# A change to a kernel

A Trainium2 kernel in raw Bass. Each change is traced through the code before it is run; then its result is given, and at the end why.

## The inputs

From the reference program:

~~~python
kernel_name = 'mk_pixart_resid_d1_seqx_r4_7f76ab'
~~~

The reference program's inputs, by name, type and shape:

~~~text
x: float32 [32, 128, 512]
ctx_2048: float32 [32, 128, 512]
itok_B_779_1933: int32 [32]
L0_ffn_router_w: float32 [512, 8]
L0_ffn_gate_up_w: float32 [8, 512, 512]
L0_ffn_down_w: float32 [8, 256, 512]
L0_ffn_shared_gate_w: float32 [512, 256]
L0_ffn_shared_up_w: float32 [512, 256]
L0_ffn_shared_down_w: float32 [256, 512]
~~~

## The kernel

This version passes the check below. Parts that the changes do not touch are left out, as marked.

~~~python
from contextlib import ExitStack
import numpy as np
import concourse.bass as bass
# ... lines 4 to 9 stand in the diff
ACT = mybir.ActivationFunctionType
AX = mybir.AxisListType
P = 128
B, ROWS, L = 32, 128, 512
H, DH = 8, 16
SETS, HS = 2, 4
KT = L // P
# ... lines 17 to 24 left out
STACK = len(Q_PART) * DH
SLOT = 32
LN_EPS = 1e-5
SCALE = 1.0 / (64 ** 0.5 * float(np.log(20)))
T = B * ROWS
D = L
E, F = 8, 256
TOP = 2
DC = D // P
FC = F // P
TILES = T * TOP // P + E - 1
def live(n, count=B):
    return 0 <= n < count if isinstance(n, int) else True
def run_steps(eng, step, first, lo, hi, last, ring=2):
    for b in range(first, lo):
        step(b, b % ring)
    with eng.Fori(0, (hi - lo) // ring) as i:
        b = eng.snap(i * ring + lo)
        for k in range(ring):
            step(b + k, (lo + k) % ring)
    for b in range(hi, last + 1):
        step(b, b % ring)
# ... lines 47 to 51 left out
def wait_apart(nc, dve, semaphore, value, mark, slot=1):
    dve.wait_ge(semaphore, value)
# ... lines 54 to 56 left out
def drain_ring(eng, sems, count, inc=16):
# ... lines 58 to 61 left out
def attention(nc, x, ctx_in, lengths, x2_dram, keep):
# ... lines 63 to 66 left out
    with ExitStack() as ctx:
        sb = lambda name, shape, dt: ctx.enter_context(nc.sbuf_tensor(name, shape, dt))
        ps = lambda name, shape, dt: ctx.enter_context(nc.psum_tensor(name, shape, dt))
        sem = lambda name: ctx.enter_context(nc.semaphore(name))
# ... lines 71 to 102 left out
        ident = keep["ident"]
# ... lines 104 to 106 left out
        turn_ps = ps("turn_ps", [P, L], F32)
# ... lines 108 to 147 left out
        def _(sp):
# ... lines 149 to 190 left out
            def load_parts(t, p):
# ... lines 192 to 196 left out
                sp.dma_start(rden_rows[:, p], at(rden_dram, t).rearrange("h (o f) -> h o f", o=1)
                             .broadcast_to([H, DH, L])).then_inc(parts_loaded[p], 16)
# ... lines 199 to 201 left out
            def clear_rows(t):
                if isinstance(t, int) and t == 0:
# ... lines 204 to 210 stand in the diff
                if live(b + 1):
                    load_stack(b + 1, 1 - p, 1)
# ... lines 213 to 233 left out
                for dst, src in loads.get(b, ()) if isinstance(b, int) else ():
                    sp.dma_start(dst, src).then_inc(keep["weights_loaded"], 16)
# ... lines 236 to 239 left out
        def _(pool):
            nc.gpsimd.memset(ident[:, :], 0.0).then_inc(consts, 1)
# ... lines 242 to 248 left out
            def split(t, p, src, slot, rest, hi_count, done):
# ... lines 250 to 252 left out
                nc.gpsimd.tensor_tensor(second, src[:, p], first, ALU.subtract).then_inc(split_steps, 1)
                if live(t - 1):
                    pool.wait_ge(done, t)
                nc.gpsimd.tensor_tensor(rest[:, :], src[:, p], first, ALU.subtract).then_inc(split_steps, 1)
                pool.wait_ge(split_steps, n + 2)
                nc.gpsimd.tensor_tensor(third, rest[:, :], second, ALU.subtract).then_inc(done, 1)
            def split_max(t, p, s):
                n = 2 * t + s
                value = neg_max[:, p, HS * KT * s:HS * KT * (s + 1)]
# ... lines 262 to 290 left out
        def _(dve):
# ... lines 292 to 297 left out
            nc.vector.tensor_scalar(len_scale[:, :], len_ln[:, :], SCALE, None, ALU.mult).then_inc(len_ready, 1)
# ... lines 299 to 314 left out
            def norm_scale(t, p):
                dve.wait_ge(rstd_ready, t + 1)
                col = len_scale[:, t:t + 1] if isinstance(t, int) else len_scale[:, bass.ds(t, 1)]
                nc.vector.tensor_tensor(q_scale[:, :], rstd[:, :], col, ALU.mult).then_inc(norm_steps, 1)
            def norm_apply(t, p):
# ... lines 320 to 322 left out
                nc.vector.tensor_scalar(q_norm[:, p], x_in[:, p], moments[:, 0:1], q_scale[:, :],
                                        ALU.subtract, ALU.mult).then_inc(q_normed, 1)
# ... lines 325 to 327 left out
            def invert(t, p):
# ... lines 329 to 331 left out
                nc.vector.reciprocal(rden[:, p], den[:, p]).then_inc(rden_ready, 1)
# ... lines 333 to 336 left out
            def max_first(t, p, s):
                if not (isinstance(t, int) and t == 0):
                    dve.wait_ge(nm_turned, 2 * t + s - 1)
                dve.wait_ge(max_done, PAIRS * t + PAIRS // 2 * (s + 1))
                nc.vector.tensor_copy(nm_split[:, s, 0], neg_max[:, p, HS * KT * s:HS * KT * (s + 1)])\
# ... lines 342 to 347 stand in the diff
                for i in range(PAIRS):
                    if live(b + 1):
                        row_max(b + 1, 1 - p, i)
                    if live(b + 1) and i % (PAIRS // 2) == PAIRS // 2 - 1:
# ... lines 352 to 360 stand in the diff
            nc.scalar.activation(len_ln[:, :], len_f[:, :], ACT.Ln).then_inc(len_ready, 1)
            def copy_v(t, p):
# ... lines 363 to 367 left out
                nc.scalar.activation(v_t[:, p, :, :, 0:DH], turn_ps[:, :].rearrange(
                    "k (t d h) -> k t h d", t=KT, h=H), ACT.Copy).then_inc(v_copied, 1)
# ... lines 370 to 381 left out
            def copy_o(t, p, s):
# ... lines 383 to 385 left out
                nc.scalar.activation(o_sb[:, p, s], o_ps[:, :], ACT.Copy).then_inc(o_copied, 1)
# ... lines 387 to 406 left out
        def _(pe):
# ... lines 408 to 412 left out
            def turn_v(t, p):
                turn_free(t, 2 * t)
                pe.wait_ge(ctx_loaded[p], landed(t, p))
                for k in range(KT):
                    last = nc.tensor.transpose(turn_ps[:, k * P:(k + 1) * P], ctx_sb[:, p, k * P:(k + 1) * P],
# ... lines 418 to 426 left out
            def scores_for_max(t, p, h, pair):
# ... lines 428 to 432 left out
                for c in range(2):
                    q0 = (2 * pair + c) * P
                    last = nc.tensor.matmul(smax_ps[:, i % 2, c], stack[0:STACK, p, 0, h, q0:q0 + P],
# ... lines 436 to 448 left out
            def attend(t, p, s, g, half):
# ... lines 450 to 457 left out
                for j in range(HS):
                    last = nc.tensor.matmul(o_ps[SLOT * j:SLOT * (j + 1), cols], v_t[:, p, g, HS * s + j, :],
# ... lines 460 to 462 left out
                if half == 1:
                    last.then_inc(pv_done, 1)
# ... lines 465 to 484 left out
                            turn_v(b + 1, 1 - p)
# ... lines 486 to 493 stand in the diff
        sem = lambda name: ctx.enter_context(nc.semaphore(name))
        x2_in = sb("r_x2_in", [P, RING, D], F32)
        xn = sb("r_xn", [P, 2, D], F32)
        xt = sb("r_xt", [P, 2, DC, P], F32)
# ... lines 498 to 502 left out
        rstd = sb("r_rstd", [P, 1], F32)
# ... lines 504 to 515 stand in the diff
        xt_copied = sem("r_xt_copied")
# ... lines 517 to 523 left out
        def _(sp):
            def step(t, p):
# ... lines 526 to 528 left out
                if isinstance(t, int) and 4 <= t < 4 + E:
                    sp.dma_start(keep["down"][:, t - 4], down_w[t - 4].rearrange("(c p) n -> p c n", p=P))\
                        .then_inc(down_loaded, 16)
            run_steps(sp, step, 0, 12, 32, 31, RING)
            sp.wait_ge(down_loaded, 16 * E)
# ... lines 534 to 547 stand in the diff
            def norm_moments(t):
                wait_apart(nc, dve, steps, 3 * t + 1, mark)
                nc.vector.bn_aggr(moments[:, :], stats[:, :]).then_inc(steps, 1)
            def norm_var(t):
                dve.wait_ge(steps, 3 * t + 2)
                nc.vector.tensor_scalar(var_eps[:, :], moments[:, 1:2], LN_EPS, None, ALU.add).then_inc(steps, 1)
            def norm_apply(t, p):
# ... lines 555 to 557 left out
                nc.vector.tensor_scalar(xn[:, p % 2], x2_in[:, p],
                                        moments[:, 0:1], rstd[:, :], ALU.subtract, ALU.mult).then_inc(normed, 1)
# ... lines 560 to 571 left out
            def step(b, p):
# ... lines 573 to 583 left out
                if old:
# ... lines 585 to 593 stand in the diff
                    act.wait_ge(logits_done, t - 1)
                nc.scalar.activation(xt[:, p], turn_ps[:, p].rearrange("k (c t) -> k c t", c=DC), ACT.Copy)\
                    .then_inc(xt_copied, 1)
            def keep_xn(t, p):
                nc.scalar.activation(keep["xn"][:, column(t), :], xn[:, p:p + 1], ACT.Copy).then_inc(xn_kept, 1)
            def copy_logits(t, p):
                act.wait_ge(logits_done, t + 1)
                if live(t - 2):
                    act.wait_ge(top_steps, 2 * (t - 1))
# ... lines 603 to 613 stand in the diff
                pe.wait_ge(normed, t + 1)
                if live(t - 2):
                    pe.wait_ge(xt_copied, t - 1)
                for c in range(DC):
                    last = nc.tensor.transpose(turn_ps[:, p, c * P:(c + 1) * P], xn[:, p, c * P:(c + 1) * P],
                                               keep["ident"][:, :])
                last.then_inc(turned, 1)
            def router(t, p):
                if isinstance(t, int) and t == 0:
                    pe.wait_ge(keep["weights_loaded"], keep["weights_count"])
                pe.wait_ge(xt_copied, t + 1)
                if live(t - 2):
                    pe.wait_ge(logits_copied, t - 1)
                for c in range(DC):
# ... lines 628 to 633 stand in the diff
                if live(b - 1):
                    router(b - 1, 1 - p)
            run_steps(pe, step, 0, 4, 32, 32)
EARLY = 18
PLAN_END = 5
class SharedExpert:
    def __init__(self, nc, ctx, name, tile_of, count, keep):
        sb = lambda part, shape: ctx.enter_context(nc.sbuf_tensor(f"{name}_{part}", shape, F32))
        ps = lambda part, shape: ctx.enter_context(nc.psum_tensor(f"{name}_{part}", shape, F32))
# ... lines 643 to 650 stand in the diff
        self.ht_ps = ps("ht_ps", [P, 2, 512])
        self.down_ps = ps("down_ps", [P, 2, D])
# ... lines 653 to 658 stand in the diff
        self.hid_turned = sem("hid_turned")
# ... lines 660 to 664 left out
    def scalar_step(self, act, j, p):
        if live(j, self.count):
            self.silu(act, j, p)
        if live(j + 1, self.count):
            self.copy_xt(act, j + 1)
        if live(j + 2, self.count):
            self.place_x(j + 2)
# ... lines 672 to 689 stand in the diff
        if live(j - 1):
# ... lines 691 to 700 stand in the diff
        if live(j + 1, self.count):
# ... lines 702 to 704 left out
        if live(j - 1, self.count):
            self.down(pe, j - 1, 1 - p)
        if live(j, self.count):
            self.turn_hidden(pe, j, p)
# ... lines 709 to 715 stand in the diff
        last.then_inc(self.turned, 1)
    def gate_up(self, pe, j, p):
# ... lines 718 to 726 stand in the diff
        if live(j - 2):
# ... lines 728 to 734 stand in the diff
        if live(j - 2):
            pe.wait_ge(self.acc_done, j - 1)
        for c in range(FC):
            last = self.nc.tensor.matmul(self.down_ps[:, p], self.hid_t[:, c], self.keep["shared_down"][:, c],
                                         start=(c == 0), stop=(c == FC - 1))
        last.then_inc(self.down_done, 1)
def dispatch(nc, x2_dram, acc_dram, keep):
# ... lines 742 to 744 left out
    xn = keep["xn"]
    rows_dram = keep["rows_dram"]
    with ExitStack() as ctx:
        sb = lambda name, shape, dt: ctx.enter_context(nc.sbuf_tensor(name, shape, dt))
        ps = lambda name, shape, dt: ctx.enter_context(nc.psum_tensor(name, shape, dt))
        sem = lambda name: ctx.enter_context(nc.semaphore(name))
# ... lines 751 to 756 left out
        ones = sb("p_ones", [P, P], BF16)
        before = sb("p_before", [P, P], BF16)
        chosen = sb("p_chosen", [P, TOP, B, E], BF16)
        either = sb("p_either", [P, B, E], BF16)
        count = sb("p_count", [P, B, E], F32)
        pos = sb("p_pos", [P, TOP, B], F32)
        over = sb("p_over", [P, E, MAXT], BF16)
        tiles = sb("p_tiles", [P, E], F32)
        ends = sb("p_ends", [P, 2, E], F32)
# ... lines 766 to 771 stand in the diff
        upto, place = (scaled[:, SLOTS - 1, k].rearrange("p (a b e) -> p a b e", a=2, b=B) for k in range(TOP))
# ... lines 773 to 779 left out
        row_scaled = sem("s_row_scaled")
        scattered = [sem(f"s_scattered{k}") for k in range(SLOTS)]
        tile_of = lambda j: j + EARLY - PLAN_END if isinstance(j, int) and j < PLAN_END else j - PLAN_END
        shared = SharedExpert(nc, ctx, "s", tile_of, EARLY, keep)
        block = ctx.enter_context(nc.Block())
        @block.sync
        def _(sp):
            def load(j, p):
                if isinstance(j, int) and RING <= j < RING + PLAN_END:
                    sp.wait_ge(acc_written, 16 * (j - RING + 1))
                elif live(j - RING):
                    sp.wait_ge(shared.acc_done, j - RING + 1)
                sp.dma_start(x2[:, p], at(x2_dram, tile_of(j))).then_inc(x2_loaded[p], 16)
            def write(j, p):
                sp.wait_ge(shared.acc_done, j + 1)
# ... lines 795 to 805 left out
        def _(pool):
            nc.gpsimd.iota(iota_e[:, :], pattern=[[1, E]], base=0, channel_multiplier=0).then_inc(iotas, 1)
            nc.gpsimd.iota(iota_k[:, :], pattern=[[P, MAXT]], base=0, channel_multiplier=0).then_inc(iotas, 1)
            nc.gpsimd.iota(iota_t[:, :], pattern=[[1, TILES]], base=0, channel_multiplier=0).then_inc(iotas, 1)
            nc.gpsimd.memset(ones[:, :], 1.0).then_inc(masks, 1)
# ... lines 811 to 814 left out
            for t in range(B):
                pool.wait_ge(row_scaled, TOP * (t + 1))
# ... lines 817 to 823 left out
        def _(dve):
            V = nc.vector
            done = [0]
            def then(instruction):
                done[0] += 1
                instruction.then_inc(chain, 1)
                dve.wait_ge(chain, done[0])
# ... lines 831 to 867 left out
            def plan_places(now):
                then(V.tensor_tensor(place[:, 0], upto[:, now], count[:, :, :], ALU.subtract))
                then(V.tensor_tensor(place[:, 1], place[:, 0], starts[:, :, :].broadcast_to([P, B, E]), ALU.add))
                then(V.tensor_tensor(place[:, 0], place[:, 1], plan_ps[:, 0].rearrange("p (b e) -> p b e", b=B),
                                     ALU.add))
            def plan_pick(k):
                then(V.tensor_tensor(upto[:, k], chosen[:, k], place[:, 0], ALU.mult))
                then(V.tensor_reduce(pos[:, k], upto[:, k], AX.X, ALU.add))
                then(V.tensor_copy(keep["place"][:, :, k], pos[:, k]))
            def plan_owners(cur):
# ... lines 878 to 884 stand in the diff
                    dve.wait_ge(prob_done, 1)
                if not (isinstance(n, int) and n == 0):
                    dve.wait_ge(scattered[slot], 16 * TOP * n)
# ... lines 888 to 894 stand in the diff
                if isinstance(j, int) and j < PLAN_END:
                    total = x2[:, p:p + 1]
                else:
                    dve.wait_ge(row_scaled, TOP * (j - PLAN_END + 1))
                    total = xn[:, column(tile_of(j)), :]
# ... lines 900 to 907 stand in the diff
                step(b, p)
# ... lines 909 to 914 stand in the diff
            now = plan_running_counts()
# ... lines 916 to 920 left out
            for k in range(TOP):
# ... lines 922 to 927 stand in the diff
            nc.scalar.activation(keep["prob"][:, :, :], keep["top_val"][:, :, :], ACT.Sigmoid).then_inc(prob_done, 1)
            shared.scalar_start()
            run_steps(act, lambda j, p: shared.scalar_step(act, j, p), -1, 3, EARLY - 3, EARLY - 1)
        @block.tensor
        def _(pe):
            def rank():
# ... lines 934 to 937 left out
                nc.tensor.matmul(plan_ps[:, 1], ones[:, :], flags, start=True, stop=True).then_inc(ranked, 1)
# ... lines 939 to 941 left out
def experts(nc, y_dram, keep):
    RING = 4
    rows = keep["rows_dram"].rearrange("(i p) d -> i p d", p=P)
    N = TILES
    with ExitStack() as ctx:
        sb = lambda name, shape, dt: ctx.enter_context(nc.sbuf_tensor(name, shape, dt))
# ... lines 948 to 954 stand in the diff
        y = sb("e_y", [P, 2, D], F32)
        turn_ps = ps("e_turn_ps", [P, D], F32)
        gu_ps = ps("e_gu_ps", [P, 2, 2 * F], F32)
        ht_ps = ps("e_ht_ps", [P, 2, 512], F32)
        down_ps = ps("e_down_ps", [P, 2, D], F32)
# ... lines 960 to 965 stand in the diff
        hid_turned = sem("e_hid_turned")
        hid_copied = sem("e_hid_copied")
        down_done = sem("e_down_done")
        y_done = sem("e_y_done")
# ... lines 970 to 972 left out
        def _(sp):
            def step(i, p):
# ... lines 975 to 978 left out
                if live(i, N):
                    sp.wait_ge(y_done, i + 1)
                    sp.dma_start(at(y_dram, i), y[:, p % 2]).then_inc(y_written[p % 2], 16)
            run_steps(sp, step, -3, 4, N - 3, N - 1, RING)
            drain_ring(sp, y_written, N)
        @block.vector
        def _(dve):
            def hidden(t, p):
                dve.wait_ge(gated, t + 1)
# ... lines 988 to 993 stand in the diff
                    dve.wait_ge(down_done, t - 1)
                nc.vector.tensor_copy(hid_t[:, p], ht_ps[:, p, 0:F].rearrange("k (c t) -> k c t", c=FC))\
                    .then_inc(hid_copied, 1)
            def copy_y(t, p):
# ... lines 998 to 1030 stand in the diff
            def owner(t):
                return pe.value_load(keep["owner"][0:1, column(t)], min_val=0, max_val=E - 1)
# ... lines 1033 to 1039 stand in the diff
                last.then_inc(turned, 1)
            def gate_up(t, p):
                e = owner(t)
# ... lines 1043 to 1052 stand in the diff
                if live(t - 2, N):
                    pe.wait_ge(hid_copied, t - 1)
                for c in range(FC):
                    last = nc.tensor.transpose(ht_ps[:, p, c * P:(c + 1) * P], hid[:, p, c * P:(c + 1) * P],
                                               keep["ident"][:, :])
                last.then_inc(hid_turned, 1)
            def down(t, p):
                e = owner(t)
                pe.wait_ge(hid_copied, t + 1)
                if live(t - 2, N):
                    pe.wait_ge(y_done, t - 1)
                for c in range(FC):
                    last = nc.tensor.matmul(down_ps[:, p], hid_t[:, p, c],
                                            keep["down_flat"][:, bass.ds(e * (FC * D) + c * D, D)],
                                            start=(c == 0), stop=(c == FC - 1))
                last.then_inc(down_done, 1)
# ... lines 1069 to 1078 left out
def combine(nc, x2_dram, acc_dram, y_dram, out, keep):
    RING = 4
    Y_RING = 2 * RING
    LATE = B - EARLY
    total = keep["xn"]
    y_rows = y_dram.rearrange("i p d -> (i p) d")
    with ExitStack() as ctx:
        sb = lambda name, shape, dt: ctx.enter_context(nc.sbuf_tensor(name, shape, dt))
        sem = lambda name: ctx.enter_context(nc.semaphore(name))
# ... lines 1088 to 1095 left out
        shared = SharedExpert(nc, ctx, "c", lambda j: j + EARLY, LATE, keep)
        block = ctx.enter_context(nc.Block())
        @block.sync
        def _(sp):
            def load(j, p):
                if live(j - RING):
                    sp.wait_ge(shared.acc_done, j - RING + 1)
                sp.dma_start(x2[:, p], at(x2_dram, EARLY + j)).then_inc(x2_loaded[p], 16)
            def write(t):
                sp.wait_ge(out_done, t + 1)
                sp.dma_start(at(out, t), total[:, column(t), :]).then_inc(out_written, 16)
# ... lines 1107 to 1127 left out
        def _(dve):
            def accumulate(j, p):
                dve.wait_ge(shared.down_done, j + 1)
                dve.wait_ge(x2_loaded[p], landed(j, p, 16, RING))
                nc.vector.tensor_tensor(total[:, column(EARLY + j), :], x2[:, p:p + 1],
                                        shared.down_ps[:, p % 2:p % 2 + 1], ALU.add).then_inc(shared.acc_done, 1)
            def finish(t, p, late):
                dve.wait_ge(gathered[p], landed(t, p, 32, Y_RING))
                nc.vector.tensor_tensor(y[:, p, 0], y[:, p, 0], y[:, p, 1], ALU.add).then_inc(summed, 1)
                if late:
                    dve.wait_ge(shared.acc_done, t - EARLY + 1)
                dve.wait_ge(summed, t + 1)
# ... lines 1140 to 1152 stand in the diff
        @block.scalar
        def _(act):
            shared.scalar_start()
            run_steps(act, lambda j, p: shared.scalar_step(act, j, p), -1, 3, LATE - 3, LATE - 1)
# ... lines 1157 to 1159 left out
def program(nc, x, ctx_2048, itok_B_779_1933, router_w, gate_up_w, down_w, shared_gate_w, shared_up_w,
            shared_down_w, out):
    scr = lambda name, shape: nc.dram_tensor(name, shape, F32, kind="Internal").ap()
    x2_dram = scr("x2_dram", [B, P, D])
    acc_dram = scr("acc_dram", [PLAN_END, P, D])
# ... lines 1165 to 1188 stand in the diff
        attention(nc, x, ctx_2048, itok_B_779_1933, x2_dram, keep)
        keep["top_val"] = sb("top_val_all", [P, B, TOP], F32)
        keep["top_idx"] = sb("top_idx_all", [P, B, TOP], F32)
# ... lines 1192 to 1197 stand in the diff
            keep["down"] = down_flat[:, :].rearrange("p (e c n) -> p e c n", e=E, c=FC)
            route(nc, x2_dram, down_w, keep)
# ... lines 1200 to 1223 left out
~~~

## The check

Each version is built for the chip and then run in the instruction-level simulator with its race detector on. The run must end, and the outputs must be finite and agree with the reference within bounds. A version can fail by a data race, a semaphore race, a deadlock, NaN or inf, wrong values, a read of memory that it has not written, or a refusal by the build. The simulator fills memory that was never written with NaN and refuses most reads of bytes that still belong to an earlier tile.

## Change 1, to the kernel above

~~~diff
--- before.py
+++ after.py
@@ -4,6 +4,7 @@
 from concourse import mybir
 F32 = mybir.dt.float32
 BF16 = mybir.dt.bfloat16
+F16 = mybir.dt.float16
 I32 = mybir.dt.int32
 U32 = mybir.dt.uint32
 ALU = mybir.AluOpType
@@ -204,7 +205,7 @@
                     sp.wait_ge(consts, 6)
                 sp.dma_start(at(keep["rows_dram"].rearrange("(b r) d -> b r d", b=B), t), zeros[:, :])\
                     .then_inc(zeros_written, 16)
-            loads = {b: [] for b in (0, 1, 2, 3, 4, 29, 30, 31, 32)}
+            loads = {b: [] for b in (0, 1, 2, 3)}
             for n, load_of in enumerate(keep["weight_loads"]):
                 loads[list(loads)[n % len(loads)]].append(load_of)
             def step(b, p):
@@ -342,6 +343,11 @@
                     .then_inc(nm_first, 1)
             between = {0: (k_first, norm_stats), 1: (norm_moments, norm_var), 3: (norm_scale, norm_apply),
                        4: (q_first,)}
+            def weight_max(c):
+                dve.wait_ge(keep["weights_loaded"], keep["weights_count"])
+                chunk = chunk_32(keep["gate_up"], c)
+                nc.vector.tensor_reduce(keep["chunk_max"][:, column(c)], chunk, AX.X, ALU.max,
+                                        apply_absolute_value=True)
             def step(b, p):
                 if isinstance(b, int) and b == -1:
                     nc.vector.memset(stack[STACK:STACK + PARTS, :, 1, :, :], 1.0).then_inc(shift_ones, 1)
@@ -352,9 +358,16 @@
                         max_first(b + 1, 1 - p, i // (PAIRS // 2))
                     for part in between.get(i, ()) if live(b + 2) else ():
                         part(b + 2, p)
+                    if i == 9 and (not isinstance(b, int) or FIRST_MAX <= b < B):
+                        weight_max(b)
+                    if i > 9 and isinstance(b, int) and B - 3 <= b < B:
+                        n = 6 * (b - B + 3) + i - 10
+                        if n < FIRST_MAX + CHUNKS - B:
+                            weight_max(n if n < FIRST_MAX else B + n - FIRST_MAX)
                     if i == 12 and live(b - 1):
                         invert(b - 1, 1 - p)
-            run_steps(dve, step, -2, 3, 29, 32)
+            FIRST_MAX = 5
+            run_steps(dve, step, -2, FIRST_MAX, 29, 32)
         @block.scalar
         def _(act):
             act.wait_ge(len_ready, 1)
@@ -486,8 +499,21 @@
             run_steps(pe, step, -1, 1, 31, 32)
 def column(t):
     return slice(t, t + 1) if isinstance(t, int) else bass.ds(t, 1)
+EXPERTS = E + 1
+CHUNKS = EXPERTS * DC
+X_SCALE = 512.0
+W_TOP = 8192.0
+SCALE_STEPS = 17
+WHOLE = ((0, 0), (0, 1), (1, 0))
+def chunk_32(w, c):
+    return w[:, c * 2 * F:(c + 1) * 2 * F] if isinstance(c, int) else w[:, bass.ds(c * 2 * F, 2 * F)]
+def chunk_16(w, c, part):
+    at_ = c * 4 * F + part * 2 * F
+    return w[:, at_:at_ + 2 * F] if isinstance(c, int) else w[:, bass.ds(at_, 2 * F)]
 def route(nc, x2_dram, down_w, keep):
     RING = 4
+    w32 = keep["gate_up"]
+    w16 = keep["gate_up_16"]
     with ExitStack() as ctx:
         sb = lambda name, shape, dt: ctx.enter_context(nc.sbuf_tensor(name, shape, dt))
         ps = lambda name, shape, dt: ctx.enter_context(nc.psum_tensor(name, shape, dt))
@@ -504,12 +530,28 @@
         logits = sb("r_logits", [P, 2, E], F32)
         top_val = sb("r_top_val", [P, 2, 8], F32)
         top_idx = sb("r_top_idx", [P, 2, 8], U32)
+        ones = sb("r_ones", [P, P], F32)
+        col_max = sb("r_col_max", [P, EXPERTS], F32)
+        top_w = sb("r_top_w", [EXPERTS, 1], F32)
+        pow_tmp = sb("r_pow_tmp", [EXPERTS, 3], F32)
+        powers = sb("r_powers", [EXPERTS, 2], F32)
+        diagonal = sb("r_diagonal", [EXPERTS, 2, EXPERTS], F32)
+        chunk_scale = sb("r_chunk_scale", [P, EXPERTS, DC], F32)
+        staged = sb("r_staged", [P, 2, 2 * F], F32)
+        pause = sb("r_pause", [1, 4], F32)
+        scale_ps = ps("r_scale_ps", [P, 512], F32)
         turn_ps = ps("r_turn_ps", [P, 2, D], F32)
         logit_ps = ps("r_logit_ps", [P, 2, 512], F32)
         x2_loaded = [sem(f"x2_loaded{k}") for k in range(RING)]
         down_loaded = sem("down_loaded")
         steps = sem("r_norm_steps")
         power_ready = sem("r_power_ready")
+        pause_ready = sem("r_pause_ready")
+        scale_steps = sem("r_scale_steps")
+        scale_turned = sem("r_scale_turned")
+        staged_ready = sem("r_staged_ready")
+        high_ready = sem("r_high_ready")
+        low_ready = sem("r_low_ready")
         rstd_ready = sem("r_rstd_ready")
         normed = sem("r_normed")
         turned = sem("r_turned")
@@ -534,14 +576,53 @@
         @block.gpsimd
         def _(pool):
             nc.gpsimd.memset(power[:, :], -0.5).then_inc(power_ready, 1)
+            nc.gpsimd.memset(ones[:, :], 1.0).then_inc(power_ready, 1)
             pool.wait_ge(power_ready, 1)
+            def low_part(c, p):
+                pool.wait_ge(high_ready, c + 1)
+                nc.gpsimd.tensor_tensor(chunk_16(w16, c, 1), staged[:, p], chunk_16(w16, c, 0), ALU.subtract)\
+                    .then_inc(low_ready, 1)
             def step(t, p):
                 pool.wait_ge(steps, 3 * t + 3)
                 nc.gpsimd.tensor_tensor(rstd[:, :], var_eps[:, :], power[:, :], ALU.pow).then_inc(rstd_ready, 1)
-            run_steps(pool, step, 0, 0, 32, 31)
+                if live(t - 1):
+                    low_part(t - 1, 1 - p)
+            run_steps(pool, step, 0, 2, 32, 31)
+            for c in range(B - 1, CHUNKS):
+                low_part(c, c % 2)
         @block.vector
         def _(dve):
             nc.vector.memset(mark[:, :], 0.0)
+            nc.vector.memset(pause[:, :], 0.0).then_inc(pause_ready, 1)
+            done = [0]
+            def then(instruction):
+                done[0] += 1
+                instruction.then_inc(scale_steps, 1)
+                dve.wait_ge(scale_steps, done[0])
+            def power_of_two(out, value, tmp):
+                then(nc.vector.tensor_scalar(tmp[:, 0:1], value, float(2 ** 23 + 1), None, ALU.mult))
+                then(nc.vector.tensor_tensor(tmp[:, 1:2], tmp[:, 0:1], value, ALU.subtract))
+                then(nc.vector.tensor_tensor(out, tmp[:, 0:1], tmp[:, 1:2], ALU.subtract))
+            def scales():
+                V = nc.vector
+                then(V.tensor_reduce(col_max[:, :], keep["chunk_max"][:, :].rearrange("p (e c) -> p e c", c=DC),
+                                     AX.X, ALU.max))
+                dve.wait_ge(scale_turned, 1)
+                then(V.tensor_reduce(top_w[:, :], scale_ps[0:EXPERTS, 0:P], AX.X, ALU.max))
+                then(V.tensor_scalar(top_w[:, :], top_w[:, :], 1e-30, None, ALU.max))
+                then(V.reciprocal(powers[:, 1:2], top_w[:, :]))
+                power_of_two(powers[:, 0:1], powers[:, 1:2], pow_tmp)
+                then(V.reciprocal(pow_tmp[:, 2:3], powers[:, 0:1]))
+                power_of_two(powers[:, 1:2], pow_tmp[:, 2:3], pow_tmp)
+                then(V.tensor_scalar(powers[:, 0:1], powers[:, 0:1], W_TOP, None, ALU.mult))
+                then(V.tensor_scalar(powers[:, 1:2], powers[:, 1:2], 1.0 / (W_TOP * X_SCALE), None, ALU.mult))
+                for k in range(2):
+                    then(V.tensor_scalar(diagonal[:, k], keep["ident"][0:EXPERTS, 0:EXPERTS], powers[:, k:k + 1],
+                                         None, ALU.mult))
+                dve.wait_ge(scale_turned, 2)
+                then(V.tensor_copy(chunk_scale[:, :, :], scale_ps[:, 0:EXPERTS].rearrange("p (e o) -> p e o", o=1)
+                                   .broadcast_to([P, EXPERTS, DC])))
+                then(V.tensor_copy(keep["unscale"][:, :], scale_ps[:, EXPERTS:2 * EXPERTS]))
             def norm_stats(t, p):
                 dve.wait_ge(x2_loaded[p], landed(t, p, 16, RING))
                 nc.vector.bn_stats(stats[:, :], x2_in[:, p]).then_inc(steps, 1)
@@ -585,9 +666,21 @@
                     keep_top(b - 2, p % 2)
                 if new:
                     norm_apply(b + 1, (p + 1) % RING)
+            scales()
             run_steps(dve, step, -1, 3, 31, 33, RING)
         @block.scalar
         def _(act):
+            def scaled_chunk(c, p):
+                if live(c - 2, CHUNKS):
+                    act.wait_ge(low_ready, c - 1)
+                    nc.scalar.activation(pause[:, 1:2], pause[:, 0:1], ACT.Copy)
+                e_scale = chunk_scale[:, :, :].rearrange("p e c -> p (e c)")[:, column(c)]
+                nc.scalar.activation(staged[:, p], chunk_32(w32, c), ACT.Identity, scale=e_scale)\
+                    .then_inc(staged_ready, 1)
+            def high_part(c, p):
+                act.wait_ge(staged_ready, c + 1)
+                nc.scalar.activation(pause[:, 2:3], pause[:, 0:1], ACT.Copy)
+                nc.scalar.activation(chunk_16(w16, c, 0), staged[:, p], ACT.Copy).then_inc(high_ready, 1)
             def copy_xt(t, p):
                 act.wait_ge(turned, t + 1)
                 if live(t - 2):
@@ -603,11 +696,19 @@
                 nc.scalar.activation(logits[:, p], logit_ps[:, p, 0:E], ACT.Copy).then_inc(logits_copied, 1)
             def step(b, p):
                 if live(b):
+                    scaled_chunk(b, p)
                     copy_xt(b, p)
                     keep_xn(b, p)
                 if live(b - 1):
                     copy_logits(b - 1, 1 - p)
+                if live(b):
+                    high_part(b, p)
+            act.wait_ge(pause_ready, 1)
+            act.wait_ge(scale_steps, SCALE_STEPS)
             run_steps(act, step, 0, 4, 32, 32)
+            for c in range(B, CHUNKS):
+                scaled_chunk(c, c % 2)
+                high_part(c, c % 2)
         @block.tensor
         def _(pe):
             def turn(t, p):
@@ -628,6 +729,13 @@
                     last = nc.tensor.matmul(logit_ps[:, p, 0:E], xt[:, p, c], keep["router"][:, c],
                                             start=(c == 0), stop=(c == DC - 1))
                 last.then_inc(logits_done, 1)
+            pe.wait_ge(scale_steps, 1)
+            nc.tensor.transpose(scale_ps[0:EXPERTS, 0:P], col_max[:, :], keep["ident"][:, :]).then_inc(scale_turned, 1)
+            pe.wait_ge(scale_steps, SCALE_STEPS - 2)
+            pe.wait_ge(power_ready, 2)
+            nc.tensor.matmul(scale_ps[:, 0:2 * EXPERTS], ones[0:EXPERTS, :],
+                             diagonal[:, :, :].rearrange("q k e -> q (k e)"), start=True, stop=True)\
+                .then_inc(scale_turned, 1)
             def step(b, p):
                 if live(b):
                     turn(b, p)
@@ -643,8 +751,9 @@
         sem = lambda part: ctx.enter_context(nc.semaphore(f"{name}_{part}"))
         self.nc, self.tile_of, self.count, self.keep = nc, tile_of, count, keep
         self.x = sb("x", [P, 1, D])
-        self.xt = sb("xt", [P, DC, P])
-        self.hid = sb("hid", [P, 2, F])
+        self.xt = ctx.enter_context(nc.sbuf_tensor(f"{name}_xt", [P, 2, DC, P], F16))
+        self.hid = sb("hid", [P, F])
+        self.up = sb("up", [P, F])
         self.hid_t = sb("hid_t", [P, FC, P])
         self.turn_ps = ps("turn_ps", [P, D])
         self.gu_ps = ps("gu_ps", [P, 2, 2 * F])
@@ -653,6 +762,8 @@
         self.x_placed = sem("x_placed")
         self.turned = sem("turned")
         self.xt_copied = sem("xt_copied")
+        self.xt_low = sem("xt_low")
+        self.up_done = sem("up_done")
         self.gu_done = sem("gu_done")
         self.gated = sem("gated")
         self.hid_done = sem("hid_done")
@@ -672,18 +783,19 @@
         if live(j, self.count):
             self.copy_hidden(act, j, p)
     def place_x(self, j):
-        self.nc.scalar.activation(self.x[:, :, :], self.keep["xn"][:, column(self.tile_of(j)), :], ACT.Copy)\
-            .then_inc(self.x_placed, 1)
+        self.nc.scalar.activation(self.x[:, :, :], self.keep["xn"][:, column(self.tile_of(j)), :], ACT.Copy,
+                                  scale=X_SCALE).then_inc(self.x_placed, 1)
     def silu(self, act, j, p):
         act.wait_ge(self.gu_done, j + 1)
-        if live(j - 2):
-            act.wait_ge(self.hid_turned, j - 1)
-        self.nc.scalar.activation(self.hid[:, p], self.gu_ps[:, p, 0:F], ACT.Silu).then_inc(self.gated, 1)
+        if live(j - 1):
+            act.wait_ge(self.hid_turned, j)
+        self.nc.scalar.activation(self.hid[:, :], self.gu_ps[:, p, 0:F], ACT.Silu,
+                                  scale=self.keep["unscale"][:, E:E + 1]).then_inc(self.gated, 1)
     def copy_xt(self, act, j):
         act.wait_ge(self.turned, j + 1)
         if live(j - 1):
             act.wait_ge(self.gu_done, j)
-        self.nc.scalar.activation(self.xt[:, :, :], self.turn_ps[:, :].rearrange("k (c t) -> k c t", c=DC),
+        self.nc.scalar.activation(self.xt[:, 0], self.turn_ps[:, :].rearrange("k (c t) -> k c t", c=DC),
                                   ACT.Copy).then_inc(self.xt_copied, 1)
     def copy_hidden(self, act, j, p):
         act.wait_ge(self.hid_turned, j + 1)
@@ -691,10 +803,27 @@
             act.wait_ge(self.down_done, j)
         self.nc.scalar.activation(self.hid_t[:, :, :], self.ht_ps[:, p, 0:F].rearrange("k (c t) -> k c t", c=FC),
                                   ACT.Copy).then_inc(self.hid_copied, 1)
+    def low_xt(self, dve, j):
+        dve.wait_ge(self.xt_copied, j + 1)
+        if live(j - 1):
+            dve.wait_ge(self.gu_done, j)
+        self.nc.vector.tensor_tensor(self.xt[:, 1], self.turn_ps[:, :].rearrange("k (c t) -> k c t", c=DC),
+                                     self.xt[:, 0], ALU.subtract).then_inc(self.xt_low, 1)
     def hidden(self, dve, j, p):
+        dve.wait_ge(self.gu_done, j + 1)
+        if live(j - 1):
+            dve.wait_ge(self.hid_done, j)
+        self.nc.vector.tensor_scalar(self.up[:, :], self.gu_ps[:, p, F:], self.keep["unscale"][:, E:E + 1], None,
+                                     ALU.mult).then_inc(self.up_done, 1)
         dve.wait_ge(self.gated, j + 1)
-        self.nc.vector.tensor_tensor(self.hid[:, p], self.hid[:, p], self.gu_ps[:, p, F:], ALU.mult)\
+        dve.wait_ge(self.up_done, j + 1)
+        self.nc.vector.tensor_tensor(self.hid[:, :], self.hid[:, :], self.up[:, :], ALU.mult)\
             .then_inc(self.hid_done, 1)
+    def vector_step(self, dve, j, p):
+        if live(j, self.count):
+            self.hidden(dve, j, p)
+        if live(j + 1, self.count):
+            self.low_xt(dve, j + 1)
     def tensor_step(self, pe, j, p, between=None):
         if live(j, self.count):
             self.gate_up(pe, j, p)
@@ -709,7 +838,7 @@
     def turn(self, pe, j):
         pe.wait_ge(self.x_placed, j + 1)
         if live(j - 1):
-            pe.wait_ge(self.xt_copied, j)
+            pe.wait_ge(self.xt_low, j)
         for c in range(DC):
             last = self.nc.tensor.transpose(self.turn_ps[:, c * P:(c + 1) * P], self.x[:, 0, c * P:(c + 1) * P],
                                             self.keep["ident"][:, :])
@@ -718,9 +847,13 @@
         pe.wait_ge(self.xt_copied, j + 1)
         if live(j - 2):
             pe.wait_ge(self.hid_done, j - 1)
-        for c in range(DC):
-            last = self.nc.tensor.matmul(self.gu_ps[:, p], self.xt[:, c], self.keep["shared_gu"][:, c],
-                                         start=(c == 0), stop=(c == DC - 1))
+        for x_part, w_part in WHOLE:
+            if x_part == 1:
+                pe.wait_ge(self.xt_low, j + 1)
+            for c in range(DC):
+                last = self.nc.tensor.matmul(self.gu_ps[:, p], self.xt[:, x_part, c],
+                                             chunk_16(self.keep["gate_up_16"], E * DC + c, w_part),
+                                             start=(x_part + w_part + c == 0), stop=(x_part == 1 and c == DC - 1))
         last.then_inc(self.gu_done, 1)
     def turn_hidden(self, pe, j, p):
         pe.wait_ge(self.hid_done, j + 1)
@@ -728,7 +861,7 @@
             pe.wait_ge(self.hid_copied, j - 1)
         for c in range(FC):
             last = self.nc.tensor.transpose(self.ht_ps[:, p, c * P:(c + 1) * P],
-                                            self.hid[:, p, c * P:(c + 1) * P], self.keep["ident"][:, :])
+                                            self.hid[:, c * P:(c + 1) * P], self.keep["ident"][:, :])
         last.then_inc(self.hid_turned, 1)
     def down(self, pe, j, p):
         pe.wait_ge(self.hid_copied, j + 1)
@@ -766,6 +899,7 @@
         starts = sb("p_starts", [P, 1, E], F32)
         passed = sb("p_passed", [P, TILES, E], BF16)
         owner = sb("p_owner", [P, TILES], F32)
+        tile_tmp = sb("p_tile_tmp", [P, TILES], F32)
         plan_ps = ps("p_plan_ps", [P, 2, B * E], F32)
         x2 = sb("s_x2", [P, RING, D], F32)
         scaled = sb("s_scaled", [P, SLOTS, TOP, D], F32)
@@ -878,7 +1012,16 @@
                 then(V.tensor_tensor(passed[:, :, :], num_t[:, :, :].broadcast_to([P, TILES, E]),
                                      ends[:, cur:cur + 1, :].broadcast_to([P, TILES, E]), ALU.is_ge))
                 then(V.tensor_reduce(owner[:, :], passed[:, :, :], AX.X, ALU.add))
-                then(V.tensor_scalar(keep["owner"][:, :], owner[:, :], float(E - 1), None, ALU.min))
+                then(V.tensor_scalar(owner[:, :], owner[:, :], float(E - 1), None, ALU.min))
+                then(V.tensor_copy(keep["owner"][:, :], owner[:, :]))
+            def plan_unscale():
+                for e in range(E):
+                    into = keep["tile_unscale"] if e == 0 else tile_tmp
+                    then(V.tensor_scalar(into[:, :], owner[:, :], float(e), keep["unscale"][:, e:e + 1],
+                                         ALU.is_equal, ALU.mult))
+                    if e > 0:
+                        then(V.tensor_tensor(keep["tile_unscale"][:, :], keep["tile_unscale"][:, :], tile_tmp[:, :],
+                                             ALU.add))
             def scale(n, slot):
                 t = n * SLOTS + slot
                 if isinstance(t, int) and t == 0:
@@ -888,7 +1031,7 @@
                 for k in range(TOP):
                     prob = keep["prob"][:, column(t), k:k + 1].rearrange("p o k -> p (o k)")
                     V.tensor_scalar(scaled[:, slot, k], xn[:, column(t), :].rearrange("p o d -> p (o d)"), prob,
-                                    None, ALU.mult).then_inc(row_scaled, 1)
+                                    X_SCALE, ALU.mult, ALU.mult).then_inc(row_scaled, 1)
             def accumulate(j, p):
                 dve.wait_ge(shared.down_done, j + 1)
                 dve.wait_ge(x2_loaded[p], landed(j, p, 16, RING))
@@ -900,8 +1043,7 @@
                 V.tensor_tensor(total, x2[:, p:p + 1], shared.down_ps[:, p % 2:p % 2 + 1], ALU.add)\
                     .then_inc(shared.acc_done, 1)
             def step(b, p):
-                if live(b, EARLY):
-                    shared.hidden(dve, b, p % 2)
+                shared.vector_step(dve, b, p % 2)
                 if live(b - 1):
                     accumulate(b - 1, (p - 1) % RING)
             def step_and_scale(b, p):
@@ -909,6 +1051,7 @@
                 for slot in range(SLOTS):
                     if live((b - PLAN_END) * SLOTS + slot):
                         scale(b - PLAN_END, slot)
+            shared.low_xt(dve, 0)
             step(0, 0)
             plan_choices()
             step(1, 1)
@@ -922,6 +1065,7 @@
                 plan_pick(k)
             step(4, 0)
             plan_owners(cur)
+            plan_unscale()
             run_steps(dve, step_and_scale, PLAN_END, PLAN_END + 2, PLAN_END + 10, EARLY, RING)
         @block.scalar
         def _(act):
@@ -948,7 +1092,8 @@
         ps = lambda name, shape, dt: ctx.enter_context(nc.psum_tensor(name, shape, dt))
         sem = lambda name: ctx.enter_context(nc.semaphore(name))
         x = sb("e_x", [P, RING, D], F32)
-        xt = sb("e_xt", [P, 2, DC, P], F32)
+        xt = sb("e_xt", [P, 2, DC, P], F16)
+        pause = sb("e_pause", [1, 4], F32)
         gate = sb("e_gate", [P, 2, F], F32)
         hid = sb("e_hid", [P, 2, F], F32)
         hid_t = sb("e_hid_t", [P, 2, FC, P], F32)
@@ -960,6 +1105,8 @@
         x_loaded = [sem(f"e_x_loaded{k}") for k in range(RING)]
         turned = sem("e_turned")
         xt_copied = sem("e_xt_copied")
+        xt_low = sem("e_xt_low")
+        pause_ready = sem("e_pause_ready")
         gu_done = sem("e_gu_done")
         gated = sem("e_gated")
         hid_done = sem("e_hid_done")
@@ -988,6 +1135,12 @@
                 if live(t - 2, N):
                     dve.wait_ge(hid_turned, t - 1)
                 nc.vector.tensor_tensor(hid[:, p], gate[:, p], gu_ps[:, p, F:], ALU.mult).then_inc(hid_done, 1)
+            def low_xt(t):
+                dve.wait_ge(xt_copied, t + 1)
+                if live(t - 1, N):
+                    dve.wait_ge(gu_done, t)
+                nc.vector.tensor_tensor(xt[:, 1], turn_ps[:, :].rearrange("k (c t) -> k c t", c=DC), xt[:, 0],
+                                        ALU.subtract).then_inc(xt_low, 1)
             def copy_hidden(t, p):
                 dve.wait_ge(hid_turned, t + 1)
                 if live(t - 2, N):
@@ -998,33 +1151,40 @@
                 dve.wait_ge(down_done, t + 1)
                 if live(t - 2, N):
                     dve.wait_ge(y_written[p], landed(t - 2, p))
-                nc.vector.tensor_copy(y[:, p], down_ps[:, p]).then_inc(y_done, 1)
+                nc.vector.tensor_scalar(y[:, p], down_ps[:, p], keep["tile_unscale"][:, column(t)], None,
+                                        ALU.mult).then_inc(y_done, 1)
             def step(i, p):
                 if live(i, N):
                     hidden(i, p)
+                if live(i + 1, N):
+                    low_xt(i + 1)
                 if live(i - 1, N):
                     copy_y(i - 1, 1 - p)
                 if live(i, N):
                     copy_hidden(i, p)
-            run_steps(dve, step, 0, 4, N - 1, N)
+            nc.vector.memset(pause[:, :], 0.0).then_inc(pause_ready, 1)
+            run_steps(dve, step, -1, 4, N - 1, N)
         @block.scalar
         def _(act):
             def copy_xt(t, p):
                 act.wait_ge(turned, t + 1)
-                if live(t - 2, N):
-                    act.wait_ge(gu_done, t - 1)
-                nc.scalar.activation(xt[:, p], turn_ps[:, :].rearrange("k (c t) -> k c t", c=DC), ACT.Copy)\
+                if live(t - 1, N):
+                    act.wait_ge(gu_done, t)
+                nc.scalar.activation(xt[:, 0], turn_ps[:, :].rearrange("k (c t) -> k c t", c=DC), ACT.Copy)\
                     .then_inc(xt_copied, 1)
             def silu(t, p):
                 act.wait_ge(gu_done, t + 1)
                 if live(t - 2, N):
                     act.wait_ge(hid_done, t - 1)
-                nc.scalar.activation(gate[:, p], gu_ps[:, p, 0:F], ACT.Silu).then_inc(gated, 1)
+                nc.scalar.activation(pause[:, 1:2], pause[:, 0:1], ACT.Copy)
+                nc.scalar.activation(gate[:, p], gu_ps[:, p, 0:F], ACT.Silu,
+                                     scale=keep["tile_unscale"][:, column(t)]).then_inc(gated, 1)
             def step(i, p):
                 if live(i, N):
                     silu(i, p)
                 if live(i + 1, N):
                     copy_xt(i + 1, 1 - p)
+            act.wait_ge(pause_ready, 1)
             run_steps(act, step, -1, 3, N - 2, N - 1)
         @block.tensor
         def _(pe):
@@ -1033,7 +1193,7 @@
             def turn(t, p):
                 pe.wait_ge(x_loaded[p], landed(t, p, 16, RING))
                 if live(t - 1, N):
-                    pe.wait_ge(xt_copied, t)
+                    pe.wait_ge(xt_low, t)
                 for c in range(DC):
                     last = nc.tensor.transpose(turn_ps[:, c * P:(c + 1) * P], x[:, p, c * P:(c + 1) * P],
                                                keep["ident"][:, :])
@@ -1043,10 +1203,15 @@
                 pe.wait_ge(xt_copied, t + 1)
                 if live(t - 2, N):
                     pe.wait_ge(hid_done, t - 1)
-                for c in range(DC):
-                    last = nc.tensor.matmul(gu_ps[:, p], xt[:, p, c],
-                                            keep["gate_up"][:, bass.ds(e * (DC * 2 * F) + c * 2 * F, 2 * F)],
-                                            start=(c == 0), stop=(c == DC - 1))
+                for x_part, w_part in WHOLE:
+                    if x_part == 1:
+                        pe.wait_ge(xt_low, t + 1)
+                    for c in range(DC):
+                        at_ = e * (DC * 4 * F) + (c * 4 * F + w_part * 2 * F)
+                        last = nc.tensor.matmul(gu_ps[:, p], xt[:, x_part, c],
+                                                keep["gate_up_16"][:, bass.ds(at_, 2 * F)],
+                                                start=(x_part + w_part + c == 0),
+                                                stop=(x_part == 1 and c == DC - 1))
                 last.then_inc(gu_done, 1)
             def turn_hidden(t, p):
                 pe.wait_ge(hid_done, t + 1)
@@ -1140,13 +1305,13 @@
                 nc.vector.tensor_tensor(total[:, column(t), :], total[:, column(t), :], y[:, p:p + 1, 0], ALU.add)\
                     .then_inc(out_done, 1)
             def step(j, p, late):
-                if live(j, LATE):
-                    shared.hidden(dve, j, p % 2)
+                shared.vector_step(dve, j, p % 2)
                 if live(j - 1, LATE):
                     accumulate(j - 1, (p - 1) % RING)
                 for k in range(2):
                     finish(2 * j + k, 2 * p + k, late)
             dve.wait_ge(acc_loaded, 16)
+            shared.low_xt(dve, 0)
             run_steps(dve, lambda j, p: step(j, p, False), 0, 1, EARLY // 2, EARLY // 2 - 1, RING)
             run_steps(dve, lambda j, p: step(j, p, True), EARLY // 2, EARLY // 2, LATE - 1, B // 2 - 1,
                       RING)
@@ -1165,24 +1330,24 @@
     y_dram = scr("y_dram", [TILES, P, D])
     with ExitStack() as ctx:
         sb = lambda name, shape, dt: ctx.enter_context(nc.sbuf_tensor(name, shape, dt))
-        gate_up = sb("gate_up", [P, E * DC * 2 * F], F32)
-        shared_gu = sb("shared_gu", [P, DC, 2 * F], F32)
+        gate_up = sb("gate_up", [P, CHUNKS * 2 * F], F32)
         shared_down = sb("shared_down", [P, FC, D], F32)
         router = sb("router", [P, DC, E], F32)
         keep = {
             "rows_dram": scr("rows_dram", [TILES * P, D]),
             "ident": sb("ident", [P, P], F32),
             "router": router,
-            "shared_gu": shared_gu,
             "shared_down": shared_down,
             "gate_up": gate_up,
+            "gate_up_16": gate_up[:, :].bitcast(F16),
+            "chunk_max": sb("chunk_max", [P, CHUNKS], F32),
             "weights_loaded": ctx.enter_context(nc.semaphore("weights_loaded")),
         }
-        gu_e = gate_up[:, :].rearrange("p (e c n) -> p e c n", e=E, c=DC)
+        gu_e = gate_up[:, :].rearrange("p (e c n) -> p e c n", e=EXPERTS, c=DC)
         keep["weight_loads"] = [(gu_e[:, e], gate_up_w[e].rearrange("(c p) n -> p c n", p=P)) for e in range(E)]
         keep["weight_loads"] += [
-            (shared_gu[:, :, 0:F], shared_gate_w.rearrange("(c p) n -> p c n", p=P)),
-            (shared_gu[:, :, F:], shared_up_w.rearrange("(c p) n -> p c n", p=P)),
+            (gu_e[:, E, :, 0:F], shared_gate_w.rearrange("(c p) n -> p c n", p=P)),
+            (gu_e[:, E, :, F:], shared_up_w.rearrange("(c p) n -> p c n", p=P)),
             (shared_down[:, :, :], shared_down_w.rearrange("(c p) n -> p c n", p=P)),
             (router[:, :, :], router_w.rearrange("(c p) n -> p c n", p=P))]
         keep["weights_count"] = 16 * len(keep["weight_loads"])
@@ -1192,6 +1357,8 @@
         keep["prob"] = sb("prob_all", [P, B, TOP], F32)
         keep["place"] = sb("place_all", [P, B, TOP], U32)
         keep["owner"] = sb("owner_all", [P, TILES], I32)
+        keep["unscale"] = sb("unscale", [P, EXPERTS], F32)
+        keep["tile_unscale"] = sb("tile_unscale", [P, TILES], F32)
         keep["xn"] = sb("xn_all", [P, B, D], F32)
         with nc.sbuf_tensor("down", [P, E * FC * D], F32) as down_flat:
             keep["down_flat"] = down_flat
~~~

### Trace

1. Hunks in order.
- `F16` is added.
- Attention sync: weight loads move to steps 0..3.
- Attention vector: new `weight_max(c)` waits on `weights_loaded`, reads `gate_up` chunk c, writes `chunk_max[:, c]`; the loop starts at `FIRST_MAX = 5`.
- Constants: `EXPERTS` 9, `CHUNKS` 36, `SCALE_STEPS` 17, helpers `chunk_32`, `chunk_16`.
- Route: new SBUF tiles, PSUM `scale_ps`, six semaphores; pool `low_part`; vector `scales()`; scalar `scaled_chunk`, `high_part`; tensor transpose and matmul into `scale_ps`.
- SharedExpert: `xt` becomes F16 high/low, `hid` single, new `up`, `xt_low`, `up_done`; `hidden` now reads `gu_ps[:, p, F:]` before waiting on `gated`.
- dispatch: `plan_unscale`, `X_SCALE`, `low_xt`.
- experts: F16 `xt`, `pause`, `low_xt`, scaled `silu` and `copy_y`.
- combine: `vector_step`, `low_xt`.
- program: `gate_up` grows to 36 chunks with an F16 view; `chunk_max`, `unscale`, `tile_unscale`.

2. Coverage of `chunk_max`. At `i == 9`, b = 5..28 (loop) and 29..31 write columns 5..31. For b = 29, n = i − 10 = 0..5; b = 30 gives 6..11; the bound is 5 + 36 − 32 = 9. n = 0..4 gives columns 0..4, n = 5..8 gives 32..35. All 36 are written if `PAIRS` is 16, which `max_done` counts and `i == 12` suggest; its definition is left out. The loop 5..29 has 12 trips, with parity `(5 + k) % 2` correct. Different columns do not overlap, and the reader is in the next block.

3. Sync loop of attention. `loads.get(b)` works only for int b. The vector wait on `weights_count` at b = 5 needs steps 0..3 unrolled; the `run_steps` call is left out, and the old keys 0..4 were int steps, so 0..3 are issued.

4. Count of `scale_steps`. `col_max` 1, `top_w` 2 and 3, reciprocal 4, `power_of_two` 5..7, reciprocal 8, 9..11, two multiplies 12 and 13, diagonals 14 and 15, `chunk_scale` 16, `unscale` 17. The tensor engine waits for 15 = `SCALE_STEPS - 2` (both diagonals, and the read of `scale_ps` at step 2 is done); scalar waits for 17. The counts agree. `power_ready` ≥ 1 on pool: both memsets sit on one queue and the first increments first in order, so a semaphore race is unlikely. The tensor wait for 2 covers both.

5. Route PSUM. `scale_ps` 1 bank, `turn_ps` 2, `logit_ps` 2: 5 of 8. The matmul writes [128, 18] from `ones[0:9]` and `diagonal` [9, 18], legal.

6. In-place split. `chunk_16(c, 0)` starts at F16 element c·1024, the same bytes as `chunk_32(c)` (c·2048 bytes). `scaled_chunk(c)` reads the chunk into `staged[:, p]`; `high_part` overwrites the first half after `staged_ready ≥ c + 1`; `low_part` writes the second half after `high_ready ≥ c + 1`. `staged[:, p]` is reused at c + 2 after `low_ready ≥ c + 1`. Pool: step t runs `low_part(t − 1)` with slot 1 − p, c = 0..30, then 31..35: in order. Pool's `low_part(t − 1)` needs scalar step t − 1, whose `copy_xt(t − 1)` needs `normed` of t − 1, from `rstd` of t − 1, issued earlier. Scalar `scaled_chunk(b)` needs `low_part(b − 2)` at pool step b − 1, which needs `steps ≥ 3b`, vector work on tile b − 1 done around step b − 2; the printed waits show no cycle.

7. SharedExpert `gu_ps`. Shape `[P, 2, 2 * F]` F32: slot p is 512 values, 2048 bytes, exactly one bank, holding gate in `0:F` and up in `F:`. Before the change: `silu` read `gu_ps[:, p, 0:F]` on scalar, and `hidden` did `dve.wait_ge(self.gated, j + 1)` before reading `gu_ps[:, p, F:]`, so the two engines took the bank in turn. After it:
- scalar: `act.wait_ge(self.gu_done, j + 1)`, `act.wait_ge(self.hid_turned, j)`, then Silu reads the bank.
- vector: `dve.wait_ge(self.gu_done, j + 1)`, `dve.wait_ge(self.hid_done, j)`, then `tensor_scalar(self.up, self.gu_ps[:, p, F:], ...)` reads the same bank, all 128 partitions. The wait on `gated` comes only after.

Does another path order them? For j = 0 in dispatch: vector runs `low_xt(0)`, then `hidden(0)` waits `gu_done ≥ 1`. Scalar step −1 runs `copy_xt(0)`, `place_x(1)`; step 0 runs `silu(0)` waiting `gu_done ≥ 1`. Both are released by the same increment, with no semaphore between them in either direction. For a middle j = 8: vector's previous wait is `xt_copied ≥ 9` in `low_xt(8)`, given in scalar step 7, before `silu(8)`. No order again. The Trainium skill, page "PSUM — Partial Sum Buffer", states that a ScalarE read and a VectorE read of one bank and quadrant collide even at disjoint columns, with error 1004 and wrong data. This is an unordered pair on one bank on every trip.

8. Remaining SharedExpert orders. `hid` single: `silu(j)` waits `hid_turned ≥ j`. `up` is rewritten after `hid_done ≥ j`. `turn_ps`: scalar read, then `low_xt` after `xt_copied`, and `turn(j)` after `xt_low ≥ j`. `xt[:, 0]` and `xt[:, 1]` are rewritten after `gu_done ≥ j`. Matmul group: `start` only at (0,0), c = 0; `stop` at (1,0), c = 3; the low part waits `xt_low ≥ j + 1`. These close.

9. experts. `hidden` still waits `gated ≥ t + 1` before reading `gu_ps`, so the bank is serialised there. Vector now starts at −1 and runs `low_xt(0)`. N = 64 + 7 = 71; the loop 4..70 has 33 trips; step 70 skips `low_xt(71)`, step 69 gives `low_xt(70)`. `pause[:, 1:2]` is rewritten each `silu` with only `gated`-unrelated waits between; scalar waits `hid_done ≥ t − 1`, which covers write t − 2, while write t − 1 is covered through `gu_done ≥ t + 1` only if a later scalar increment implies it: `xt_copied` of tile t follows it on the queue. A lesser risk, and met later.

10. Values. The up half is unscaled at `copy_y` through the linear `down`. Scaled weights are at most about 2·8192, and x·512 stays under the F16 limit for normalised values below 128. SBUF: `gate_up` absorbs `shared_gu`; route adds about 5 KiB; the total cannot be formed from the printed lines.

11. Weighing. Attention and route show only minor risks (SBUF room, `power_ready`). The first fault that follows from printed lines is in dispatch, at j = 0 of the shared expert: the Silu on scalar and the `up` multiply on vector read the same `gu_ps` bank after the same `gu_done` increment with nothing ordering them. The forecast is a PSUM bank conflict reported as a data race.

Verdict before the run: it fails with a data race (chance of passing: 22 in 100).

### Result

The version failed with a data race.

~~~text
PsumBankConflict: PSUM bank conflict (core 0): Activation READ(s_gu_ps) and the earlier DVE READ(s_gu_ps) both use PSUM bank 2, partitions 0-31, and nothing orders them: the earlier instruction is DVE instruction #1278 and engine Activation is only synchronized with DVE instructions through #1277.
Prior Instruction I-4592 : DVE TensorScalarPtr wait:S[s_gu_done]>=1 out=[dt.float32@s_up_set:[[256, 128], [1, 256]]] in=[dt.float32@s_gu_ps_set+256:[[1024, 128], [1, 256]], dt.float32@unscale_set+8:[[9, 128], [1, 1]]] op0=AluOpType.mult reverse0=False op1=AluOpType.bypass reverse1=False apply_transpose=False is_tensor_scalar_addr=False is_scalar_tensor_tensor=False is_tensor_tensor_scan=False negate_second_output=False  update:S[s_up_done]++1
Current Instruction I-5275 : ACT Activation wait:S[s_gu_done]>=1 out=[dt.float32@s_hid_set:[[256, 128], [1, 256]]] in=[dt.float32@s_gu_ps_set:[[1024, 128], [1, 256]], 0, dt.float32@unscale_set+8:[[9, 128], [1, 1]], 0] func=ActivationFunctionType.Silu  update:S[s_gated]++1
~~~

## Trying a fix

Step 7 found this fault: Activation's Silu and DVE instruction #1278 (`TensorScalarPtr`) both read `s_gu_ps`, PSUM bank 2, after `S[s_gu_done]>=1`. The repair must put the existing `gated` wait ahead of the `up` read, for dispatch and `combine` alike.

~~~diff
--- before.py
+++ after.py
@@ -812,9 +812,9 @@
     def hidden(self, dve, j, p):
         dve.wait_ge(self.gu_done, j + 1)
+        dve.wait_ge(self.gated, j + 1)
         if live(j - 1):
             dve.wait_ge(self.hid_done, j)
         self.nc.vector.tensor_scalar(self.up[:, :], self.gu_ps[:, p, F:], self.keep["unscale"][:, E:E + 1], None,
                                      ALU.mult).then_inc(self.up_done, 1)
-        dve.wait_ge(self.gated, j + 1)
         dve.wait_ge(self.up_done, j + 1)
         self.nc.vector.tensor_tensor(self.hid[:, :], self.hid[:, :], self.up[:, :], ALU.mult)\
~~~

`gated` reaches j + 1 only when the Silu has finished, so the vector read of `gu_ps` follows it. The next matmul into that slot waits for `hid_done`, which follows both reads. `silu` of tile j needs only the turned hidden of tile j - 1, so no cycle arises. What remains is a fault in `experts` or `combine` that this one hid, or a value out of bounds from the F16 split. Chance of passing: 85 in 100.

The patched version passed the check.

The run confirms that waiting for the Silu first clears the conflict, in `dispatch` and `combine` alike; the patched version was not run on a chip. The patch cures the fault. It gives up the overlap of the Silu with the `up` multiply. The other place to mend was `silu`, with a wait on `up_done`. "needs only the turned hidden of tile j - 1" is false: `silu` also waits `gu_done` ≥ j + 1. That count comes from `gate_up` of tile j, which does not wait for `hidden` of tile j, so there is still no cycle.

## Why change 1 failed

The Trainium skill, page "PSUM — Partial Sum Buffer", gives the rule that the message also applies: two engines must not access one bank and quadrant together, reads against reads and disjoint columns included. It measured status 1004 and wrong data for such readers, so on a chip the run could end that way whenever the two overlap. Before the change, `dve.wait_ge(self.gated, j + 1)` stood ahead of the only vector read of the bank.

The trace in hindsight. The forecast was right. Step 7 decided it, naming the pair and j = 0.

One phrase in step 7 is false: "vector's previous wait is `xt_copied ≥ 9`". `low_xt(8)` next waits `gu_done ≥ 8`, and `accumulate(6)` waits `down_done ≥ 7`. Neither follows `silu(8)`, so the finding stands.

Step 2 rested on the left-out `PAIRS`, step 3 on the left-out sync `run_steps` call, and step 10 on a space total it could not form.

No second fault was named. The doubts on `power_ready`, the `pause` rewrite and SBUF room concern lines that the patched version keeps unchanged. They are settled for the build and simulator only.

To carry over. When a change adds an access to a PSUM tile or moves it ahead of a wait, look for every access by another of the three engines (TensorE, VectorE, ScalarE) to the same bank and quadrant, reads and disjoint columns included, and find the wait that orders the two. Waiting on a common producer does not order two readers.
